# A change to a kernel

A Trainium2 kernel in raw Bass. Each change is traced through the code before it is run; then its result is given, and at the end why.

## The inputs

From the reference program:

~~~python
kernel_name = 'mk_adj_resnorm_d4_adj_r2_9ef2d0'
~~~

The reference program's inputs, by name, type and shape:

~~~text
x: float32 [5120, 64]
adj: float32 [5120, 5120]
L0_gnn_W_u: float32 [64, 64]
L0_gnn_diag_u: float32 [2048]
L0_gnn_par_u: float32 [2]
L0_gnn_W_i: float32 [64, 64]
L0_gnn_diag_i: float32 [3072]
L0_gnn_par_i: float32 [2]
L0_gnn_ln_gamma: float32 [64]
L0_gnn_ln_beta: float32 [64]
L1_gnn_W: float32 [64, 64]
L1_gnn_b: float32 [64]
L2_gnn_t: float32 [1]
L3_gnn_weight: float32 [64, 64]
L3_gnn_bias: float32 [64]
~~~

## The kernel

This version passes the check below. Parts that the changes do not touch are left out, as marked.

~~~python
from contextlib import ExitStack
import concourse.bass as bass
from concourse import mybir
P = 128
F32 = mybir.dt.float32
F32R = mybir.dt.float32r
BF16 = mybir.dt.bfloat16
I16 = mybir.dt.int16
FP8 = mybir.dt.float8e4
U8 = mybir.dt.uint8
ALU = mybir.AluOpType
ACT = mybir.ActivationFunctionType
AX_X = mybir.AxisListType.X
BANK = 512
LN_EPS = 1e-5
F_CONST, B_CONST, R_CONST = 1.0, 0.1, 0.01
MAX_NEIGH = 100
STEP = 128.0
W_UNIT = 2.0 ** (127 - MAX_NEIGH)
def resnorm_kernel(nc, x, adj, W_u, diag_u, par_u, W_i, diag_i, par_i, gamma, beta, W1, b1, W3, b3, out):
    N, F = x.shape
    K = N // P
    JP = 2
    PW = JP * P
    NP = N // PW
    KU = diag_u.shape[0] // P
    GK = 4
    NG = K // GK
    NS = K // 2
    BACK = 4
    SQRT_SLOT = 8
    P2_SLOT = NS // 2
    NB = 5
    KB = K // NB
    RW = KB * P
    MS = RW // PW
# ... lines 37 to 40 left out
    mask_d = nc.dram_tensor("mask_t", [NP, NB, P, JP * RW], U8, kind="Internal").ap()
    ctx = ExitStack()
    with ctx:
        def sb(name, shape, dt=F32):
            return ctx.enter_context(nc.sbuf_tensor(name, shape, dt))
        def sem(name):
            return ctx.enter_context(nc.semaphore(name))
        xa = sb("xa", [P, K, F])
        xb = sb("xb", [P, K, F])
# ... lines 50 to 52 left out
        mask = nat[:, :, :].rearrange("p k c -> p (k c)").bitcast(FP8).rearrange("p (j r) -> p j r", j=K)
        hT = sb("hT", [P, NB * BANK])
        mstage = [hT[:, m * BANK:(m + 1) * BANK].bitcast(FP8) for m in range(NB)]
        xT = [sb(f"xT{i}", [P, KB // 2, P]) for i in range(2)]
        hg = [sb(f"hg{i}", [P, KB, F]) for i in range(2)]
        junk = sb("junk", [P, KB, F])
# ... lines 59 to 62 left out
        wr = [[sb(f"wr{c}{i}", [P, BANK], F32R) for i in range(2)] for c in range(2)]
        wbits = [[at[0][:, 0, (2 * c + i) * BANK:(2 * c + i) * BANK + BANK // 2].bitcast(I16) for i in range(2)]
                 for c in range(2)]
        W2 = sb("W2", [P, 4, P])
        ident = sb("ident", [P, P])
        center = sb("center", [P, P])
        upto = sb("upto", [P, P], BF16)
        rest = sb("rest", [P, P], BF16)
        rows = sb("rows", [P, 4, F])
        par = sb("par", [P, 4])
# ... lines 73 to 75 left out
        dinv = sb("dinv", [P, K])
        sm = sb("sm", [P, 7, K])
        hacc = ctx.enter_context(nc.psum_tensor("hacc", [P, NB * BANK], F32))
        tacc = ctx.enter_context(nc.psum_tensor("tacc", [P, BANK], F32))
        turn = [ctx.enter_context(nc.psum_tensor(f"turn{i}", [P, BANK], F32)) for i in range(2)]
        in_small = sem("in_small")
        made_zero = sem("made_zero")
        consts = sem("consts")
# ... lines 84 to 97 left out
        cen_ready = sem("cen_ready")
        sq_ready = sem("sq_ready")
# ... lines 100 to 102 left out
        chain = sem("chain")
        hT_ready = [sem(f"hT_ready{s}") for s in range(2)]
        h_back = [sem(f"h_back{s}") for s in range(2)]
        h_read = [sem(f"h_read{s}") for s in range(2)]
        x_ready = [sem(f"x_ready{s}") for s in range(3)]
        xt_done = [sem(f"xt_done{s}") for s in range(3)]
        xT_ready = [sem(f"xT_ready{s}") for s in range(3)]
        xw_done = [sem(f"xw_done{s}") for s in range(3)]
        v_ready = [sem(f"v_ready{s}") for s in range(3)]
        dg_done = sem("dg_done")
        cnt_done = sem("cnt_done")
        bits_ready = [sem(f"bits_ready{c}") for c in range(2)]
        w_ready = [sem(f"w_ready{c}") for c in range(2)]
        w_used = sem("w_used")
        oT_ready = [sem(f"oT_ready{c}") for c in range(2)]
        o_back = sem("o_back")
        y_ready = sem("y_ready")
        passed = {nc.sync: sem("passed_sp"), nc.tensor: sem("passed_pe")}
        NVARS0, NVARS1 = 1 + 2 * NB, NP + NB
        cnt = [hacc[:, b * BANK:(b + 1) * BANK] for b in (4, 3)]
        acc = [hacc[:, b * BANK:(b + 1) * BANK] for b in (2, 1)]
        FINISH, FSTEPS, FROOT = 4, 8, 5
        def order(s):
            return list(range(NB)) if s == 0 else list(range(NB - 1, -1, -1))
        block = ctx.enter_context(nc.Block())
        def wait_alone(eng, semaphore, value):
            eng.wait_ge(semaphore, value)
            eng.sem_inc(passed[eng], 1)
        @block.sync
        def _(sp):
            sp.dma_start(xa[:, :, :], x_d).then_inc(in_small, 16)
            sp.dma_start(dg[0:KU, :], diag_u.rearrange("(k p) -> k p", p=P)).then_inc(in_small, 16)
            sp.dma_start(dg[KU:K, :], diag_i.rearrange("(k p) -> k p", p=P)).then_inc(in_small, 16)
            for i, v in enumerate((par_u, par_i)):
                sp.dma_start(par[:, 2 * i:2 * i + 2], v.rearrange("(a n) -> a n", a=1).broadcast_to([P, 2])).then_inc(in_small, 16)
            for i, v in enumerate((gamma, beta, b1, b3)):
                sp.dma_start(rows[:, i, :], v.rearrange("(a n) -> a n", a=1).broadcast_to([P, F])).then_inc(in_small, 16)
            sp.wait_ge(made_zero, 1)
            for i, w in enumerate((W_u, W_i, W1, W3)):
                for h in range(2):
                    sp.dma_start(W2[h * F:(h + 1) * F, i, h * F:(h + 1) * F], w).then_inc(in_small, 16)
            def load(column, grp):
                sp.dma_start(nat[:, GK * grp:GK * (grp + 1), :],
                             adj_d[:, GK * grp:GK * (grp + 1), bass.ds(column, PW)]).then_inc(nat_in[grp], 16)
            def store_mask(p, m):
                sp.dma_start(mask_d[bass.ds(p, 1), m, :, :].rearrange("a p c -> p (a c)"),
                             mstage[m].bitcast(U8)).then_inc(mask_out[m], 16)
            def load_group(s, p, grp, column):
                sp.wait_ge(nat_used[s], p * NG + grp + 1)
                load(column, grp)
# ... lines 153 to 168 left out
            def load_mask(r, q):
                lo = NP - 4 * (q + 1)
                sp.dma_start(mask.bitcast(U8)[:, 2 * lo:2 * lo + 8, :].rearrange("p (n j) r -> p n (j r)", j=JP),
                             mask_d[lo:lo + 4, bass.ds(r, 1), :, :].rearrange("n a p c -> p (n a) c")).then_inc(mask_in[q], 16)
# ... lines 173 to 186 left out
        def _(pool):
# ... lines 188 to 193 left out
            pool.affine_select(out=ident[:, :], in_=ident[:, :], compare_op=ALU.not_equal, fill=1.0,
                               base=0, pattern=[[-1, P]], channel_multiplier=1).then_inc(consts, 1)
            pool.affine_select(out=upto[:, :], in_=upto[:, :], compare_op=ALU.is_ge, fill=0.0,
                               base=0, pattern=[[-1, P]], channel_multiplier=1).then_inc(consts, 1)
            pool.affine_select(out=rest[:, :], in_=rest[:, :], compare_op=ALU.is_ge, fill=0.0,
                               base=0, pattern=[[1, P]], channel_multiplier=-1).then_inc(consts, 1)
            pool.wait_ge(consts, 7)
            pool.memset(center[0:F, F:P], 0.0).then_inc(consts, 1)
            pool.memset(center[F:P, 0:F], 0.0).then_inc(consts, 1)
            pool.wait_ge(consts, 9)
            pool.affine_select(out=center[:, :], in_=center[:, :], compare_op=ALU.not_equal, fill=1.0 - 1.0 / F,
                               base=0, pattern=[[-1, P]], channel_multiplier=1).then_inc(consts, 1)
            pool.affine_select(out=upto[:, :], in_=upto[:, :], compare_op=ALU.not_equal, fill=STEP * MAX_NEIGH,
                               base=0, pattern=[[-1, P]], channel_multiplier=1).then_inc(consts, 1)
            pool.affine_select(out=rest[:, :], in_=rest[:, :], compare_op=ALU.not_equal,
                               fill=-STEP * (MAX_NEIGH + 1),
                               base=0, pattern=[[-1, P]], channel_multiplier=1).then_inc(consts, 1)
            pool.wait_ge(x_ready[0], NB)
            pool.tensor_scalar(xb[:, :, :], xa[:, :, :], 2.0, None, ALU.mult).then_inc(u_ready, 1)
            pool.wait_ge(u_ready, 1)
            pool.tensor_tensor(xb[:, :, :], xb[:, :, :],
                               rows[:, 1, :].rearrange("p (a f) -> p a f", a=1).broadcast_to([P, K, F]),
                               ALU.add).then_inc(u_ready, 1)
            pool.wait_ge(xt_done[2], NB)
            pool.tensor_tensor(xb[:, :, :], xb[:, :, :],
                               rows[:, 3, :].rearrange("p (a f) -> p a f", a=1).broadcast_to([P, K, F]),
                               ALU.add).then_inc(xb3_ready, 1)
        @block.tensor
        def _(pe):
            mm = nc.tensor.matmul
            def turned(dst, src):
                return mm(dst, src, ident[0:src.shape[0], 0:src.shape[0]], start=True, stop=True, is_transpose=True)
            def project(n, i, b, src, weight):
                pe.wait_ge(x_ready[n], NB if n == 0 else i + 1)
                for q in range(KB // 2):
                    k = b * KB + 2 * q
                    last = turned(hacc[:, b * BANK + q * P:b * BANK + (q + 1) * P], src[:, k:k + 2, :].rearrange("p k f -> p (k f)"))
                last.then_inc(xt_done[n], 1)
                pe.wait_ge(xT_ready[n], i + 1)
                for q in range(KB // 2):
                    last = mm(hacc[:, b * BANK + q * P:b * BANK + (q + 1) * P], xT[i % 2][:, q, :],
                              W2[:, weight, :], start=True, stop=True)
                last.then_inc(xw_done[n], 1)
            def first_product(s, p, k):
                h = k % 2
                return mm(tacc[h * F:(h + 1) * F, 0:PW], ez[:, k, :], nat[:, k, :],
                          start=(k < 2), stop=(k >= K - 2), skip_group_check=True)
            def second_product(s, which, n, first, last_panel=False):
                c, j = n // JP, n % JP
                for h in range(2):
                    last = mm(hacc[h * F:(h + 1) * F, c * BANK:(c + 1) * BANK], tv[which][:, j, :],
                              at[which][:, j, (2 * c + h) * BANK:(2 * c + h + 1) * BANK],
                              start=(first and j == 0), stop=(last_panel and j == JP - 1), skip_group_check=True)
                return last
            def buf(s, par_):
                return par_ if s == 0 else 1 - par_
            def back(s, p, par_):
                pe.wait_ge(tT_ready[s], p)
                for j in range(JP):
                    last = turned(turn[(par_ + BACK) % 2][:, j * P:(j + 1) * P], tT[:, j * P:(j + 1) * P])
                last.then_inc(back_done[s], 1)
            def slot(s, p, par_, q, first, transposes, second_first):
                idx = q + (q >= BACK)
                if q == BACK and not first:
                    if transposes:
                        pe.wait_ge(at_ready[s], p * NS + BACK - 2 + 1)
                    back(s, p, par_)
                if q % 2 == 0:
                    pe.wait_ge(nat_in[q // 2], 16 * (p + 1) if s == 0 else 16 * (p + NP))
                if transposes:
                    if idx == BACK + 2 and not first:
                        pe.wait_ge(back_read[s], p)
                    elif idx == BACK + 2:
                        pe.wait_ge(at_ready[s], BACK - 2 + 1)
                    elif not (first and q < 2):
                        prev = p * NS + (q - 2 if q < BACK or q > BACK + 1 else q - 1)
                        pe.wait_ge(at_ready[s], prev + 1)
                    bank = turn[(par_ + idx) % 2]
                    for kk in range(2):
                        for j in range(JP):
                            last = turned(bank[:, j * PW + kk * P:j * PW + (kk + 1) * P],
                                          nat[:, 2 * q + kk, j * P:(j + 1) * P])
                    last.then_inc(tr_done[s], 1)
                if first and q % (KB // 2) == 0:
                    pe.wait_ge(v_ready[s], q // (KB // 2) + 1)
                if q == 0 and not first:
                    pe.wait_ge(tT_ready[s], p)
                for kk in range(2):
                    last = first_product(s, p, 2 * q + kk)
                if q % 2 == 1:
                    last.then_inc(nat_used[s], 1)
                if q == P2_SLOT and not first:
                    pe.wait_ge(tv_ready[s], p)
                if q >= P2_SLOT and not first:
                    second_product(s, (buf(s, par_) + 1) % 2, q - P2_SLOT, second_first)
            def panel(s, p, par_, transposes=True, second_first=False):
                for q in range(NS):
                    slot(s, p, par_, q, False, transposes, second_first)
            def panels(s):
                panel(s, 1, 1, s == 0, True)
                if s == 1:
                    pe.sem_inc(tr_done[s], 2 * NS)
                with pe.Fori(1, NP // 2) as h:
                    panel(s, 2 * h, 0)
                    panel(s, 2 * h + 1, 1)
                pe.wait_ge(at_ready[s], NP * NS)
                back(s, NP, 0)
                pe.wait_ge(tv_ready[s], NP)
                banks = order(s)
                for i, c in enumerate(banks):
                    for j in range(JP):
                        last = second_product(s, buf(s, 1), c * JP + j, False, True)
                    last.then_inc(bank_done[s], 1)
                    if i in (1, 2):
                        turn_group(s, i - 1)
            def turn_group(s, i):
                c = order(s)[i]
                pe.wait_ge(hT_ready[s], i + 1)
                if i >= 2:
                    pe.wait_ge(h_read[s], i - 1)
                for q in range(4):
                    src = hT[:, c * BANK + q * P:c * BANK + (q + 1) * P]
                    dst = turn[i % 2][:, q * P:(q + 1) * P]
                    last = mm(dst, src, center[:, :], start=True, stop=True) if s == 0 else turned(dst, src)
                last.then_inc(h_back[s], 1)
            pe.wait_ge(in_small, 16 * 17)
            pe.wait_ge(consts, 12)
            turned(tacc[:, 0:K], dg[:, :]).then_inc(dg_done, 1)
            for b in range(NB):
                project(0, b, b, xa, 0 if b * KB < KU else 1)
            for q in range(NS):
                slot(0, 0, 0, q, True, True, False)
            panels(0)
# ... lines 327 to 339 left out
                project(2, i, order(1)[i], xb, 3)
            def weigh(r, n):
                for c in range(2):
                    pe.wait_ge(w_ready[c], r * K + n + 1)
                    last = mm(acc[c], s2[:, K - 1 - n, :], wr[c][n % 2][:, :], start=(n == 0), stop=(n == K - 1),
                              skip_group_check=True)
                last.then_inc(w_used, 1)
            def turn_out(r):
                for c in range(2):
                    pe.wait_ge(oT_ready[c], r + 1)
                    for q in range(4):
                        last = turned(turn[c][:, q * P:(q + 1) * P], hT[:, c * BANK + q * P:c * BANK + (q + 1) * P])
                    last.then_inc(o_back, 1)
            def row_group(r, first):
                for n in range(K):
                    j = K - 1 - n
                    if n % 8 == 0:
                        wait_alone(pe, mask_in[n // 8], r * 16 + 16)
                    for c in range(2):
                        mm(cnt[c], upto[:, :], mask[:, j, c * BANK:(c + 1) * BANK], start=(n == 0),
                           stop=False, skip_group_check=True).then_inc(cnt_done, 1)
                    if n == 1 and not first:
                        turn_out(r - 1)
                    if n == 1 and first:
                        pe.wait_ge(v_ready[2], NB)
                    if n > 0:
                        weigh(r, n - 1)
                    for c in range(2):
                        wait_alone(pe, bits_ready[c], r * K + n + 1)
                        if n < K - 1:
                            mm(cnt[c], rest[:, :], mask[:, j, c * BANK:(c + 1) * BANK], start=False,
                               stop=False, skip_group_check=True)
                weigh(r, K - 1)
            pe.wait_ge(v_ready[2], 2)
            row_group(0, True)
            with pe.Fori(1, NB) as r:
# ... lines 376 to 378 left out
        def _(act):
            copy = ACT.Copy
            def root(i, at_, n):
                act.wait_ge(var_ready, i + 1)
                nc.scalar.activation(sm[:, 3, at_:at_ + n], sm[:, 2, at_:at_ + n], ACT.Sqrt).then_inc(sd_ready, 1)
            def squares(i, semaphore, value, src, at_):
                act.wait_ge(semaphore, value)
                if i:
                    act.wait_ge(sq_ready, i)
                for k in range(KB):
                    last = nc.scalar.activation(junk[:, k, :], src[:, k, :], ACT.Square,
                                                accum_out=sm[:, 1, at_ + k:at_ + k + 1])
                last.then_inc(sq_ready, 1)
            def project(n, i, b):
                act.wait_ge(xt_done[n], i + 1)
                nc.scalar.activation(xT[i % 2][:, :, :].rearrange("p q i -> p (q i)"),
                                     hacc[:, b * BANK:(b + 1) * BANK], copy).then_inc(xT_ready[n], 1)
            def panel(s, p, par_, first, reused):
                for q in range(NS):
                    idx = q + (q >= BACK)
                    if q == 0 and reused and s == 0:
                        act.wait_ge(mask_made, (p - 1) * NB)
                    act.wait_ge(tr_done[s], p * NS + q + 1)
                    nc.scalar.activation(at[par_ if s == 0 else 1 - par_][:, :, q * PW:(q + 1) * PW],
                                         turn[(par_ + idx) % 2][:, :].rearrange("p (j c) -> p j c", j=JP),
                                         copy).then_inc(at_ready[s], 1)
                    if q == SQRT_SLOT and s == 1 and not first:
                        root(NVARS0 + p - 1, 0, JP)
            def bank_out(s, i):
                c = order(s)[i]
                act.wait_ge(bank_done[s], i + 1)
                nc.scalar.activation(hT[:, c * BANK:(c + 1) * BANK], hacc[:, c * BANK:(c + 1) * BANK],
                                     copy).then_inc(hT_ready[s], 1)
            for b in range(NB):
                project(0, b, b)
# ... lines 414 to 419 left out
            for m in range(NB):
                act.wait_ge(mask_out[m], 16 * NP)
            bank_out(0, 0)
            bank_out(0, 1)
            for t in range(NB + 2):
                if t >= 2:
                    project(1, t - 2, t - 2)
                if 1 <= t <= NB:
                    squares(2 * t - 1, cen_ready, t, hg[(t - 1) % 2], (t - 1) * KB)
                if t < NB:
                    squares(2 * t, h_read[0], t + 1, hg[t % 2], t * KB)
                if 1 <= t <= NB:
                    root(1 + 2 * t - 1, (t - 1) * KB, KB)
                if t < NB:
                    root(1 + 2 * t, t * KB, KB)
                if t + 2 < NB:
                    bank_out(0, t + 2)
            act.wait_ge(mask_made, NP * NB)
            act.sem_inc(at_ready[1], 2 * NS)
            root(NVARS0, 0, JP)
# ... lines 440 to 443 left out
            bank_out(1, 0)
            bank_out(1, 1)
            for t in range(NB + 1):
                if t >= 1:
                    project(2, t - 1, order(1)[t - 1])
                if t < NB:
                    squares(2 * NB + t, cen_ready, NB + t + 1, hg[t % 2], order(1)[t] * KB)
                    root(NVARS0 + NP + t, order(1)[t] * KB, KB)
                if t + 2 < NB:
                    bank_out(1, t + 2)
            def row_group(r, first):
                for n in range(K):
                    act.wait_ge(cnt_done, (r * K + n) * 2 + 1)
                    nc.scalar.activation(wbits[0][n % 2], cnt[0], ACT.Relu).then_inc(bits_ready[0], 1)
                    act.wait_ge(bits_ready[0], r * K + n + 1)
                    nc.scalar.activation(wr[0][n % 2][:, :], wbits[0][n % 2].bitcast(BF16), copy).then_inc(w_ready[0], 1)
                    for c in range(2):
                        if n == FINISH + 16 * c + 2 * FROOT and not first:
                            root(NVARS0 + NVARS1 + 2 * (r - 1) + c, c * KB // 2, KB // 2)
                act.wait_ge(w_used, r * K + K)
                nc.scalar.activation(hT[:, 0:BANK], acc[0], copy).then_inc(oT_ready[0], 1)
            row_group(0, True)
            with act.Fori(1, NB) as r:
# ... lines 467 to 470 left out
        def _(dve):
            V = nc.vector
            done = [0]
            def link(ins):
                done[0] = done[0] + 1
                ins.then_inc(chain, 1)
                dve.wait_ge(chain, done[0])
            def over_f(col, n):
                return col.rearrange("p (n a) -> p n a", a=1).broadcast_to([P, n, F])
            def over_n(row, n):
                return row.rearrange("p (a f) -> p a f", a=1).broadcast_to([P, n, F])
            def inverse_root(i, at_, n):
                v, sd, r0, u = (sm[:, c, at_:at_ + n] for c in (2, 3, 4, 5))
                dve.wait_ge(sd_ready, i + 1)
                link(V.reciprocal(r0, sd))
                link(V.tensor_tensor(u, r0, r0, ALU.mult))
                link(V.tensor_tensor(u, u, v, ALU.mult))
                link(V.tensor_scalar(u, u, -0.5, 1.5, ALU.mult, ALU.add))
                link(V.tensor_tensor(u, u, r0, ALU.mult))
                return u
            def less_mean(src, at_, n):
                mean = sm[:, 0, at_:at_ + n]
                link(V.tensor_reduce(mean, src, AX_X, ALU.add))
                link(V.tensor_scalar(mean, mean, 1.0 / F, None, ALU.mult))
                return V.tensor_tensor(src, src, over_f(mean, n), ALU.subtract)
            def variance(at_, n):
                V.tensor_scalar(sm[:, 2, at_:at_ + n], sm[:, 1, at_:at_ + n], 1.0 / F, LN_EPS,
                                ALU.mult, ALU.add).then_inc(var_ready, 1)
            dve.wait_ge(in_small, 16 * 17)
            link(V.tensor_tensor(sm[:, 6, 0:1], par[:, 0:1], par[:, 1:2], ALU.mult))
            link(V.tensor_tensor(sm[:, 6, 1:2], par[:, 2:3], par[:, 3:4], ALU.mult))
            dve.wait_ge(dg_done, 1)
            link(V.tensor_scalar(g[:, 0:KU], tacc[:, 0:KU], sm[:, 6, 0:1], None, ALU.mult))
            V.tensor_scalar(g[:, KU:K], tacc[:, KU:K], sm[:, 6, 1:2], None, ALU.mult).then_inc(x_ready[0], NB)
            dve.wait_ge(x_ready[0], NB)
            def group(t, b):
                return t[:, b * KB:(b + 1) * KB, :]
            def bank(b):
                return hacc[:, b * BANK:(b + 1) * BANK].rearrange("p (n f) -> p n f", n=KB)
            for b in range(NB):
                dve.wait_ge(xw_done[0], b + 1)
                if b >= 2:
                    dve.wait_ge(v_ready[0], b - 1)
                link(V.tensor_tensor(hg[b % 2][:, :, :], bank(b), over_f(g[:, b * KB:(b + 1) * KB], KB), ALU.mult))
                V.tensor_tensor(group(ez, b), hg[b % 2][:, :, :], group(xa, b), ALU.add).then_inc(v_ready[0], 1)
            def take(s, p):
                dve.wait_ge(nat_used[s], (p + 1) * NG)
                return V.tensor_copy(tT[:, :], tacc[:, 0:PW]).then_inc(tT_ready[s], 1)
            def halves(par_):
                return turn[(par_ + BACK) % 2][:, 0:PW].rearrange("p (j h f) -> p j f h", j=JP, h=2)
            def masks(p, par_, m, first):
                rows_ = slice(m * RW, (m + 1) * RW)
                dve.wait_ge(at_ready[0], p * NS + MS * (m + 1))
                if not first:
                    dve.wait_ge(mask_out[m], p * 16)
                V.tensor_reduce(degp[:, bass.ds(p * JP, JP), m], at[par_][:, :, rows_], AX_X, ALU.add)
                V.tensor_scalar(mstage[m].rearrange("p (j r) -> p j r", j=JP), at[par_][:, :, rows_], 0.0, None,
                                ALU.not_equal, saturate=False).then_inc(mask_made, 1)
            def panel0(p, par_, first):
                if not first:
                    dve.wait_ge(back_done[0], p)
                    V.tensor_reduce(tv[1 - par_][:, :, :], halves(par_), AX_X, ALU.add).then_inc(tv_ready[0], 1)
                for m in range(NB - 1):
                    masks(p, par_, m, first)
                take(0, p)
                masks(p, par_, NB - 1, first)
# ... lines 537 to 541 left out
            dve.wait_ge(back_done[0], NP)
            V.tensor_reduce(tv[1][:, :, :], halves(0), AX_X, ALU.add).then_inc(tv_ready[0], 1)
            dve.wait_ge(mask_made, NP * NB)
            link(V.tensor_reduce(sm[:, 0, :], degp[:, :, :], AX_X, ALU.add))
            link(V.tensor_scalar(sm[:, 0, :], sm[:, 0, :], 1.0, None, ALU.add))
            link(V.tensor_scalar(sm[:, 1, :], sm[:, 0, :], 0.0, None, ALU.is_gt))
            V.tensor_scalar(sm[:, 2, :], sm[:, 0, :], 2.0 ** -100, None, ALU.max).then_inc(var_ready, 1)
            u = inverse_root(0, 0, K)
            link(V.tensor_tensor(dinv[:, :], u, sm[:, 1, :], ALU.mult))
            def turned_group(s, i):
                dve.wait_ge(h_back[s], i + 1)
                return turn[i % 2][:, :].rearrange("p (q h f) -> p h q f", q=4, h=2)
            def by_half(t):
                return t.rearrange("p (h q) f -> p h q f", h=2)
            def first_norm_ends(b):
                w = hg[b % 2][:, :, :]
                u = inverse_root(1 + 2 * b, b * KB, KB)
                link(V.tensor_tensor(w, w, over_f(u, KB), ALU.mult))
                link(V.tensor_tensor(w, w, over_n(rows[:, 0, :], KB), ALU.mult))
                link(V.tensor_tensor(w, w, group(xb, b), ALU.add))
                less_mean(w, b * KB, KB).then_inc(cen_ready, 1)
            def first_norm_starts(b):
                src = turned_group(0, b)
                if b >= 2:
                    dve.wait_ge(x_ready[1], b - 1)
                V.tensor_copy(by_half(hg[b % 2][:, :, :]), src).then_inc(h_read[0], 1)
            def make_z(b):
                dve.wait_ge(xw_done[1], b + 1)
                V.tensor_tensor(group(ez, b), bank(b), over_f(dinv[:, b * KB:(b + 1) * KB], KB),
                                ALU.mult).then_inc(v_ready[1], 1)
            dve.wait_ge(u_ready, 2)
            for t in range(NB + 2):
                if 1 <= t <= NB:
                    first_norm_ends(t - 1)
                if t < NB:
                    first_norm_starts(t)
                if t >= 2:
                    make_z(t - 2)
                if 1 <= t <= NB:
                    dve.wait_ge(sq_ready, 2 * t)
                    variance((t - 1) * KB, KB)
                if t < NB:
                    dve.wait_ge(sq_ready, 2 * t + 1)
                    variance(t * KB, KB)
                if 1 <= t <= NB:
                    b = t - 1
                    u = inverse_root(2 + 2 * b, b * KB, KB)
                    V.tensor_tensor(group(xb, b), hg[b % 2][:, :, :], over_f(u, KB), ALU.mult).then_inc(x_ready[1], 1)
            def x2_of(p, par_, column_block):
                y, sq = cy, cc
                dve.wait_ge(back_done[1], p)
                blk = bass.ds(column_block, JP)
                V.tensor_reduce(y, halves(par_), AX_X, ALU.add).then_inc(back_read[1], 1)
                dve.wait_ge(back_read[1], p)
                link(V.tensor_tensor(y, y, ez[:, blk, :], ALU.add))
                link(V.tensor_tensor(y, y, over_f(dinv[:, blk], JP), ALU.mult))
                link(V.tensor_tensor(y, y, over_n(rows[:, 2, :], JP), ALU.add))
                link(V.scalar_tensor_tensor(y, y, 0.0, xb[:, blk, :], ALU.max, ALU.add))
                link(less_mean(y, 0, JP))
                link(V.tensor_tensor(sq, y, y, ALU.mult))
                link(V.tensor_reduce(sm[:, 1, 0:JP], sq, AX_X, ALU.add))
                variance(0, JP)
                u = inverse_root(NVARS0 + p - 1, 0, JP)
                dst = tv[par_][:, :, :]
                V.tensor_tensor(dst, y, over_f(u, JP), ALU.mult).then_inc(tv_ready[1], 1)
                dve.wait_ge(tv_ready[1], p)
                V.tensor_copy(xa[:, blk, :], dst)
                link(V.tensor_scalar(sq, dst, -B_CONST, F_CONST, ALU.mult, ALU.add))
                link(V.tensor_tensor(xb[:, blk, :], sq, dst, ALU.add))
            X2_LINKS = 4 + 3 + 2 + 5 + 2
            take(1, 0)
            x2_of(1, 1, (NP - 1) * JP)
            take(1, 1)
# ... lines 615 to 627 left out
            def x3_starts(i):
# ... lines 629 to 631 left out
                src = turned_group(1, i)
                if i >= 2:
                    dve.wait_ge(x_ready[2], i - 1)
                V.tensor_tensor(by_half(w), src, by_half(group(xa, b)), ALU.mult).then_inc(h_read[1], 1)
                dve.wait_ge(h_read[1], i + 1)
                link(V.tensor_reduce(outer, w, AX_X, ALU.add))
                link(V.tensor_scalar(outer, outer, R_CONST, None, ALU.mult))
                link(V.tensor_tensor(w, group(xb, b), over_f(outer, KB), ALU.subtract))
                less_mean(w, b * KB, KB).then_inc(cen_ready, 1)
            def x3_ends(i):
                b = order(1)[i]
                u = inverse_root(NVARS0 + NP + i, b * KB, KB)
                V.tensor_tensor(group(xb, b), hg[i % 2][:, :, :], over_f(u, KB), ALU.mult).then_inc(x_ready[2], 1)
            def make_s(i):
                b = order(1)[i]
                dve.wait_ge(xw_done[2], i + 1)
                high, low = group(s2, b)[:, :, 0:F], group(s2, b)[:, :, F:2 * F]
                link(V.tensor_scalar(high, bank(b), W_UNIT, None, ALU.mult))
                V.scalar_tensor_tensor(low, bank(b), W_UNIT, high.bitcast(F32), ALU.mult, ALU.subtract).then_inc(v_ready[2], 1)
            for t in range(NB + 1):
                if t >= 1:
# ... lines 653 to 657 left out
                if t < NB:
                    dve.wait_ge(sq_ready, 2 * NB + t + 1)
                    variance(order(1)[t] * KB, KB)
            HK = KB // 2
            def finish(r, c, i):
# ... lines 663 to 682 left out
                elif i == 7:
                    V.tensor_tensor(xa[:, blk, :], o, over_f(sm[:, 5, c * HK:(c + 1) * HK], HK),
                                    ALU.mult).then_inc(y_ready, 1)
                    dve.wait_ge(y_ready, r * 2 + c + 1)
            FINISH_LINKS = 2 * (1 + 1 + 2 + 1 + 1 + 1 + 5)
            def row_group(r, first):
                for n in range(K):
                    dve.wait_ge(cnt_done, (r * K + n) * 2 + 2)
                    V.tensor_scalar(wbits[1][n % 2], cnt[1], 0.0, None, ALU.max).then_inc(bits_ready[1], 1)
                    dve.wait_ge(bits_ready[1], r * K + n + 1)
                    V.tensor_copy(wr[1][n % 2][:, :], wbits[1][n % 2].bitcast(BF16)).then_inc(w_ready[1], 1)
                    for c in range(2):
                        i, odd = divmod(n - FINISH - 16 * c, 2)
                        if not first and not odd and 0 <= i < FSTEPS:
                            finish(r - 1, c, i)
                dve.wait_ge(w_used, r * K + K)
                V.tensor_copy(hT[:, BANK:2 * BANK], acc[1]).then_inc(oT_ready[1], 1)
            row_group(0, True)
            dve.wait_ge(xb3_ready, 1)
# ... lines 702 to 709 left out
_INS = ['x', 'adj', 'L0_gnn_W_u', 'L0_gnn_diag_u', 'L0_gnn_par_u', 'L0_gnn_W_i', 'L0_gnn_diag_i', 'L0_gnn_par_i',
        'L0_gnn_ln_gamma', 'L0_gnn_ln_beta', 'L1_gnn_W', 'L1_gnn_b', 'L3_gnn_weight', 'L3_gnn_bias']
def kernel(**inputs):
# ... lines 713 to 718 left out
    for name in _INS:
        a = _np.ascontiguousarray(inputs[name])
        arrays[f"in_{name}"] = a
        args.append(nc.dram_tensor(f"in_{name}", a.shape, _mybir.dt.from_np(a.dtype), kind="ExternalInput").ap())
    shape = inputs['x'].shape
    args.append(nc.dram_tensor("out_x", shape, F32, kind="ExternalOutput").ap())
# ... lines 725 to 728 left out
~~~

## The check

Each version is built for the chip and then run in the instruction-level simulator with its race detector on. The run must end, and the outputs must be finite and agree with the reference within bounds. A version can fail by a data race, a semaphore race, a deadlock, NaN or inf, wrong values, a read of memory that it has not written, or a refusal by the build. The simulator fills memory that was never written with NaN and refuses most reads of bytes that still belong to an earlier tile.

## Change 1, to the kernel above

~~~diff
--- before.py
+++ after.py
@@ -66,6 +66,7 @@
         W2 = sb("W2", [P, 4, P])
         ident = sb("ident", [P, P])
         center = sb("center", [P, P])
+        centerg = sb("centerg", [P, P])
         upto = sb("upto", [P, P], BF16)
         rest = sb("rest", [P, P], BF16)
         rows = sb("rows", [P, 4, F])
@@ -103,7 +104,9 @@
         chain = sem("chain")
         hT_ready = [sem(f"hT_ready{s}") for s in range(2)]
         h_back = [sem(f"h_back{s}") for s in range(2)]
-        h_read = [sem(f"h_read{s}") for s in range(2)]
+        h_read = sem("h_read")
+        hg_back = sem("hg_back")
+        centerg_ready = sem("centerg_ready")
         x_ready = [sem(f"x_ready{s}") for s in range(3)]
         xt_done = [sem(f"xt_done{s}") for s in range(3)]
         xT_ready = [sem(f"xT_ready{s}") for s in range(3)]
@@ -111,14 +114,14 @@
         v_ready = [sem(f"v_ready{s}") for s in range(3)]
         dg_done = sem("dg_done")
         cnt_done = sem("cnt_done")
-        bits_ready = [sem(f"bits_ready{c}") for c in range(2)]
-        w_ready = [sem(f"w_ready{c}") for c in range(2)]
+        bits_ready = sem("bits_ready")
+        w_ready = sem("w_ready")
         w_used = sem("w_used")
         oT_ready = [sem(f"oT_ready{c}") for c in range(2)]
         o_back = sem("o_back")
         y_ready = sem("y_ready")
         passed = {nc.sync: sem("passed_sp"), nc.tensor: sem("passed_pe")}
-        NVARS0, NVARS1 = 1 + 2 * NB, NP + NB
+        NVARS0, NVARS1 = 1 + NB + 1, NP + NB
         cnt = [hacc[:, b * BANK:(b + 1) * BANK] for b in (4, 3)]
         acc = [hacc[:, b * BANK:(b + 1) * BANK] for b in (2, 1)]
         FINISH, FSTEPS, FROOT = 4, 8, 5
@@ -224,11 +227,15 @@
             def turned(dst, src):
                 return mm(dst, src, ident[0:src.shape[0], 0:src.shape[0]], start=True, stop=True, is_transpose=True)
             def project(n, i, b, src, weight):
+                turn_x(n, i, b, src)
+                project_x(n, i, b, weight)
+            def turn_x(n, i, b, src):
                 pe.wait_ge(x_ready[n], NB if n == 0 else i + 1)
                 for q in range(KB // 2):
                     k = b * KB + 2 * q
                     last = turned(hacc[:, b * BANK + q * P:b * BANK + (q + 1) * P], src[:, k:k + 2, :].rearrange("p k f -> p (k f)"))
                 last.then_inc(xt_done[n], 1)
+            def project_x(n, i, b, weight):
                 pe.wait_ge(xT_ready[n], i + 1)
                 for q in range(KB // 2):
                     last = mm(hacc[:, b * BANK + q * P:b * BANK + (q + 1) * P], xT[i % 2][:, q, :],
@@ -310,17 +317,26 @@
                 c = order(s)[i]
                 pe.wait_ge(hT_ready[s], i + 1)
                 if i >= 2:
-                    pe.wait_ge(h_read[s], i - 1)
+                    pe.wait_ge(*((sq_ready, 2 * (i - 2) + 1) if s == 0 else (h_read, i - 1)))
                 for q in range(4):
                     src = hT[:, c * BANK + q * P:c * BANK + (q + 1) * P]
                     dst = turn[i % 2][:, q * P:(q + 1) * P]
                     last = mm(dst, src, center[:, :], start=True, stop=True) if s == 0 else turned(dst, src)
                 last.then_inc(h_back[s], 1)
+                if s == 0:
+                    for q in range(4):
+                        last = mm(hacc[:, c * BANK + q * P:c * BANK + (q + 1) * P],
+                                  hT[:, c * BANK + q * P:c * BANK + (q + 1) * P], centerg[:, :], start=True, stop=True)
+                    last.then_inc(hg_back, 1)
             pe.wait_ge(in_small, 16 * 17)
             pe.wait_ge(consts, 12)
             turned(tacc[:, 0:K], dg[:, :]).then_inc(dg_done, 1)
+            turn_x(0, 0, 0, xa)
             for b in range(NB):
-                project(0, b, b, xa, 0 if b * KB < KU else 1)
+                if b + 1 < NB:
+                    turn_x(0, b + 1, b + 1, xa)
+                project_x(0, b, b, 0 if b * KB < KU else 1)
+            pe.wait_ge(centerg_ready, 1)
             for q in range(NS):
                 slot(0, 0, 0, q, True, True, False)
             panels(0)
@@ -340,7 +356,7 @@
                 project(2, i, order(1)[i], xb, 3)
             def weigh(r, n):
                 for c in range(2):
-                    pe.wait_ge(w_ready[c], r * K + n + 1)
+                    pe.wait_ge(w_ready, (r * K + n) * 2 + c + 1)
                     last = mm(acc[c], s2[:, K - 1 - n, :], wr[c][n % 2][:, :], start=(n == 0), stop=(n == K - 1),
                               skip_group_check=True)
                 last.then_inc(w_used, 1)
@@ -356,19 +372,19 @@
                     if n % 8 == 0:
                         wait_alone(pe, mask_in[n // 8], r * 16 + 16)
                     for c in range(2):
-                        mm(cnt[c], upto[:, :], mask[:, j, c * BANK:(c + 1) * BANK], start=(n == 0),
-                           stop=False, skip_group_check=True).then_inc(cnt_done, 1)
+                        cols = slice(c * BANK, (c + 1) * BANK)
+                        if n > 0:
+                            wait_alone(pe, bits_ready, (r * K + n - 1) * 2 + c + 1)
+                            mm(cnt[c], rest[:, :], mask[:, j + 1, cols], start=False, stop=False,
+                               skip_group_check=True)
+                        mm(cnt[c], upto[:, :], mask[:, j, cols], start=(n == 0), stop=False,
+                           skip_group_check=True).then_inc(cnt_done, 1)
                     if n == 1 and not first:
                         turn_out(r - 1)
                     if n == 1 and first:
                         pe.wait_ge(v_ready[2], NB)
                     if n > 0:
                         weigh(r, n - 1)
-                    for c in range(2):
-                        wait_alone(pe, bits_ready[c], r * K + n + 1)
-                        if n < K - 1:
-                            mm(cnt[c], rest[:, :], mask[:, j, c * BANK:(c + 1) * BANK], start=False,
-                               stop=False, skip_group_check=True)
                 weigh(r, K - 1)
             pe.wait_ge(v_ready[2], 2)
             row_group(0, True)
@@ -386,11 +402,14 @@
                 if i:
                     act.wait_ge(sq_ready, i)
                 for k in range(KB):
-                    last = nc.scalar.activation(junk[:, k, :], src[:, k, :], ACT.Square,
+                    last = nc.scalar.activation(junk[:, k, :],
+                                                src[:, k, :] if len(src.shape) == 3 else src[:, k // 4, k % 4, :], ACT.Square,
                                                 accum_out=sm[:, 1, at_ + k:at_ + k + 1])
                 last.then_inc(sq_ready, 1)
             def project(n, i, b):
                 act.wait_ge(xt_done[n], i + 1)
+                if n == 0 and i >= 2:
+                    act.wait_ge(xw_done[0], i - 1)
                 nc.scalar.activation(xT[i % 2][:, :, :].rearrange("p q i -> p (q i)"),
                                      hacc[:, b * BANK:(b + 1) * BANK], copy).then_inc(xT_ready[n], 1)
             def panel(s, p, par_, first, reused):
@@ -422,18 +441,17 @@
             bank_out(0, 0)
             bank_out(0, 1)
             for t in range(NB + 2):
+                if t + 2 < NB:
+                    bank_out(0, t + 2)
+                if t < NB:
+                    squares(2 * t, h_back[0], t + 1,
+                            turn[t % 2][:, :].rearrange("p (q h f) -> p h q f", q=4, h=2), t * KB)
                 if t >= 2:
                     project(1, t - 2, t - 2)
                 if 1 <= t <= NB:
                     squares(2 * t - 1, cen_ready, t, hg[(t - 1) % 2], (t - 1) * KB)
-                if t < NB:
-                    squares(2 * t, h_read[0], t + 1, hg[t % 2], t * KB)
-                if 1 <= t <= NB:
-                    root(1 + 2 * t - 1, (t - 1) * KB, KB)
-                if t < NB:
-                    root(1 + 2 * t, t * KB, KB)
-                if t + 2 < NB:
-                    bank_out(0, t + 2)
+                if t <= NB:
+                    root(1 + t, max(t - 1, 0) * KB, (1 if t in (0, NB) else 2) * KB)
             act.wait_ge(mask_made, NP * NB)
             act.sem_inc(at_ready[1], 2 * NS)
             root(NVARS0, 0, JP)
@@ -444,19 +462,18 @@
             bank_out(1, 0)
             bank_out(1, 1)
             for t in range(NB + 1):
+                if t + 2 < NB:
+                    bank_out(1, t + 2)
                 if t >= 1:
                     project(2, t - 1, order(1)[t - 1])
                 if t < NB:
                     squares(2 * NB + t, cen_ready, NB + t + 1, hg[t % 2], order(1)[t] * KB)
                     root(NVARS0 + NP + t, order(1)[t] * KB, KB)
-                if t + 2 < NB:
-                    bank_out(1, t + 2)
             def row_group(r, first):
                 for n in range(K):
-                    act.wait_ge(cnt_done, (r * K + n) * 2 + 1)
-                    nc.scalar.activation(wbits[0][n % 2], cnt[0], ACT.Relu).then_inc(bits_ready[0], 1)
-                    act.wait_ge(bits_ready[0], r * K + n + 1)
-                    nc.scalar.activation(wr[0][n % 2][:, :], wbits[0][n % 2].bitcast(BF16), copy).then_inc(w_ready[0], 1)
+                    for c in range(2):
+                        act.wait_ge(cnt_done, (r * K + n) * 2 + c + 1)
+                        nc.scalar.activation(wbits[c][n % 2], cnt[c], ACT.Relu).then_inc(bits_ready, 1)
                     for c in range(2):
                         if n == FINISH + 16 * c + 2 * FROOT and not first:
                             root(NVARS0 + NVARS1 + 2 * (r - 1) + c, c * KB // 2, KB // 2)
@@ -483,10 +500,9 @@
                 v, sd, r0, u = (sm[:, c, at_:at_ + n] for c in (2, 3, 4, 5))
                 dve.wait_ge(sd_ready, i + 1)
                 link(V.reciprocal(r0, sd))
-                link(V.tensor_tensor(u, r0, r0, ALU.mult))
+                link(V.scalar_tensor_tensor(u, r0, -0.5, r0, ALU.mult, ALU.mult))
                 link(V.tensor_tensor(u, u, v, ALU.mult))
-                link(V.tensor_scalar(u, u, -0.5, 1.5, ALU.mult, ALU.add))
-                link(V.tensor_tensor(u, u, r0, ALU.mult))
+                link(V.scalar_tensor_tensor(u, u, 1.5, r0, ALU.add, ALU.mult))
                 return u
             def less_mean(src, at_, n):
                 mean = sm[:, 0, at_:at_ + n]
@@ -497,6 +513,9 @@
                 V.tensor_scalar(sm[:, 2, at_:at_ + n], sm[:, 1, at_:at_ + n], 1.0 / F, LN_EPS,
                                 ALU.mult, ALU.add).then_inc(var_ready, 1)
             dve.wait_ge(in_small, 16 * 17)
+            dve.wait_ge(consts, 12)
+            V.tensor_tensor(centerg[:, :].rearrange("p (n f) -> p n f", n=2), center[:, :].rearrange("p (n f) -> p n f", n=2),
+                            over_n(rows[:, 0, :], 2), ALU.mult).then_inc(centerg_ready, 1)
             link(V.tensor_tensor(sm[:, 6, 0:1], par[:, 0:1], par[:, 1:2], ALU.mult))
             link(V.tensor_tensor(sm[:, 6, 1:2], par[:, 2:3], par[:, 3:4], ALU.mult))
             dve.wait_ge(dg_done, 1)
@@ -555,38 +574,35 @@
                 return t.rearrange("p (h q) f -> p h q f", h=2)
             def first_norm_ends(b):
                 w = hg[b % 2][:, :, :]
-                u = inverse_root(1 + 2 * b, b * KB, KB)
-                link(V.tensor_tensor(w, w, over_f(u, KB), ALU.mult))
-                link(V.tensor_tensor(w, w, over_n(rows[:, 0, :], KB), ALU.mult))
+                u = sm[:, 5, b * KB:(b + 1) * KB]
+                dve.wait_ge(hg_back, b + 1)
+                if b >= 2:
+                    dve.wait_ge(x_ready[1], b - 1)
+                for h in range(2):
+                    src = bank(b).rearrange("p (q h) f -> p h q f", h=2)[:, h, :, :]
+                    ins = V.tensor_tensor(w[:, 4 * h:4 * h + 4, :], src, over_f(u[:, 4 * h:4 * h + 4], 4), ALU.mult)
+                link(ins)
                 link(V.tensor_tensor(w, w, group(xb, b), ALU.add))
                 less_mean(w, b * KB, KB).then_inc(cen_ready, 1)
-            def first_norm_starts(b):
-                src = turned_group(0, b)
-                if b >= 2:
-                    dve.wait_ge(x_ready[1], b - 1)
-                V.tensor_copy(by_half(hg[b % 2][:, :, :]), src).then_inc(h_read[0], 1)
             def make_z(b):
                 dve.wait_ge(xw_done[1], b + 1)
                 V.tensor_tensor(group(ez, b), bank(b), over_f(dinv[:, b * KB:(b + 1) * KB], KB),
                                 ALU.mult).then_inc(v_ready[1], 1)
             dve.wait_ge(u_ready, 2)
             for t in range(NB + 2):
+                lo, n = max(t - 1, 0) * KB, (1 if t in (0, NB) else 2) * KB
                 if 1 <= t <= NB:
                     first_norm_ends(t - 1)
-                if t < NB:
-                    first_norm_starts(t)
                 if t >= 2:
                     make_z(t - 2)
-                if 1 <= t <= NB:
-                    dve.wait_ge(sq_ready, 2 * t)
-                    variance((t - 1) * KB, KB)
-                if t < NB:
-                    dve.wait_ge(sq_ready, 2 * t + 1)
-                    variance(t * KB, KB)
+                if t <= NB:
+                    dve.wait_ge(sq_ready, min(2 * t + 1, 2 * NB))
+                    variance(lo, n)
+                    inverse_root(1 + t, lo, n)
                 if 1 <= t <= NB:
                     b = t - 1
-                    u = inverse_root(2 + 2 * b, b * KB, KB)
-                    V.tensor_tensor(group(xb, b), hg[b % 2][:, :, :], over_f(u, KB), ALU.mult).then_inc(x_ready[1], 1)
+                    V.tensor_tensor(group(xb, b), hg[b % 2][:, :, :], over_f(sm[:, 5, b * KB:(b + 1) * KB], KB),
+                                    ALU.mult).then_inc(x_ready[1], 1)
             def x2_of(p, par_, column_block):
                 y, sq = cy, cc
                 dve.wait_ge(back_done[1], p)
@@ -608,7 +624,7 @@
                 V.tensor_copy(xa[:, blk, :], dst)
                 link(V.tensor_scalar(sq, dst, -B_CONST, F_CONST, ALU.mult, ALU.add))
                 link(V.tensor_tensor(xb[:, blk, :], sq, dst, ALU.add))
-            X2_LINKS = 4 + 3 + 2 + 5 + 2
+            X2_LINKS = 4 + 3 + 2 + 4 + 2
             take(1, 0)
             x2_of(1, 1, (NP - 1) * JP)
             take(1, 1)
@@ -632,8 +648,8 @@
                 src = turned_group(1, i)
                 if i >= 2:
                     dve.wait_ge(x_ready[2], i - 1)
-                V.tensor_tensor(by_half(w), src, by_half(group(xa, b)), ALU.mult).then_inc(h_read[1], 1)
-                dve.wait_ge(h_read[1], i + 1)
+                V.tensor_tensor(by_half(w), src, by_half(group(xa, b)), ALU.mult).then_inc(h_read, 1)
+                dve.wait_ge(h_read, i + 1)
                 link(V.tensor_reduce(outer, w, AX_X, ALU.add))
                 link(V.tensor_scalar(outer, outer, R_CONST, None, ALU.mult))
                 link(V.tensor_tensor(w, group(xb, b), over_f(outer, KB), ALU.subtract))
@@ -684,13 +700,12 @@
                     V.tensor_tensor(xa[:, blk, :], o, over_f(sm[:, 5, c * HK:(c + 1) * HK], HK),
                                     ALU.mult).then_inc(y_ready, 1)
                     dve.wait_ge(y_ready, r * 2 + c + 1)
-            FINISH_LINKS = 2 * (1 + 1 + 2 + 1 + 1 + 1 + 5)
+            FINISH_LINKS = 2 * (1 + 1 + 2 + 1 + 1 + 1 + 4)
             def row_group(r, first):
                 for n in range(K):
-                    dve.wait_ge(cnt_done, (r * K + n) * 2 + 2)
-                    V.tensor_scalar(wbits[1][n % 2], cnt[1], 0.0, None, ALU.max).then_inc(bits_ready[1], 1)
-                    dve.wait_ge(bits_ready[1], r * K + n + 1)
-                    V.tensor_copy(wr[1][n % 2][:, :], wbits[1][n % 2].bitcast(BF16)).then_inc(w_ready[1], 1)
+                    for c in range(2):
+                        dve.wait_ge(bits_ready, (r * K + n) * 2 + c + 1)
+                        V.tensor_copy(wr[c][n % 2][:, :], wbits[c][n % 2].bitcast(BF16)).then_inc(w_ready, 1)
                     for c in range(2):
                         i, odd = divmod(n - FINISH - 16 * c, 2)
                         if not first and not odd and 0 <= i < FSTEPS:
~~~

### Trace

1. The hunks, in order:
 - `centerg` is a new SBUF tile `[P, P]`, 512 bytes per partition.
 - `h_read`, `bits_ready` and `w_ready` become single semaphores; `hg_back` and `centerg_ready` are added. `NVARS0` goes from 11 to 7.
 - PE `project` splits into `turn_x` and `project_x`; pass 0 is software-pipelined over the hacc banks.
 - `turn_group` with s=0 waits on `sq_ready` and adds products with `centerg` into hacc bank c.
 - PE `row_group` moves the `rest` product to the next trip.
 - ACT `squares` accepts a 4-D source; `project` gains an `xw_done[0]` wait; the norm loop is reordered and its roots merged.
 - ACT takes both Relu steps and DVE both copies.
 - DVE `inverse_root` shrinks to four links, `centerg` is built, and the first norm reads hacc. `X2_LINKS` and `FINISH_LINKS` drop to match.

2. Sizes. A bank of 512 holds KB*F floats and KB//2 blocks of P, so KB=8, F=64, K=40, NB=5, NS=20, NP=20. The tile growth is small.

3. `centerg`: is it written before it is read? DVE waits `in_small` 16*17 (1+2+2+4+8 = 17 loads) and `consts` 12, then writes all 128 columns as 2 by 64 and increments `centerg_ready`. PE runs `pe.wait_ge(centerg_ready, 1)` before any panel. Pool reaches `consts` 12 without needing DVE. All inputs are SBUF, start at partition 0. Ordered.

4. Pipelined pass 0. PE issues turn 0, turn 1, product 0, turn 2, product 1, and so on. ACT writes `xT[i % 2]` for i=2 after `xw_done[0] >= 1`, so product 0 has finished with xT[0]. For i=4 it needs 3, so product 2 has finished. Each product overwrites its hacc bank after `xT_ready[n] >= i + 1`, when ACT has read it. DVE reads that bank after `xw_done[0]`. No fault here.

5. `inverse_root`: (r0*-0.5)*r0, times v, then (u+1.5)*r0. This equals the old r0*(1.5-0.5*v*r0*r0). Links go from 5 to 4, and both link constants fall accordingly.

6. First norm, values. The matmul gives hT slice transposed times `centerg`, the centred rows times gamma. Bank column q*128+h*64+f is read as `"p (q h) f -> p h q f"` into groups 4h+q, the order that `by_half` used. ACT has read the bank into hT (`hT_ready`) before PE overwrites it. DVE waits `hg_back`. The layout agrees.

7. `sm[:, 1, 0:8]`: who orders its new writer? The old `squares(0, h_read[0], ...)` waited for a DVE copy issued after `link(V.tensor_tensor(dinv[:, :], u, sm[:, 1, :], ALU.mult))`. The new one waits `h_back[0] >= 1`, a PE increment. PE gets there from `tv_ready[0] >= NP`, `bank_done` and `hT_ready[0]`; DVE increments `tv_ready[0]` before the degree chain. Among the printed lines nothing tells ACT that the dinv read is over. Some ACT lines before this loop are left out, including where `root(0, ...)` stands. On the printed lines this is an unordered write after read; on a typical schedule the short dinv chain probably ends first.

8. The ACT norm loop by hand. `squares` still begins with
 `act.wait_ge(semaphore, value)` and `if i: act.wait_ge(sq_ready, i)`,
 and ends with one `then_inc(sq_ready, 1)`. The index i is therefore also the number of earlier calls that must have finished.
 - t=0: `bank_out(0, 2)`, then `squares(0, ...)`: no own wait, `sq_ready` becomes 1. Then `root(1, 0, 8)`. DVE's `min(2*0+1, 10) = 1` is met, so it proceeds through variance and the root.
 - t=1: `bank_out(0, 3)`, then `squares(2, h_back[0], 2, turn[1], 8)`. `h_back[0]` reaches 2. Next comes `act.wait_ge(sq_ready, 2)`, but `sq_ready` stands at 1.

9. Can anything else supply the second increment? The printed code increments `sq_ready` only in `squares`, on ACT. The call meant to be number 1, `squares(2 * t - 1, cen_ready, t, ...)`, now stands after `squares(2 * t, ...)` in the same trip, behind the blocked wait. In the old order the calls were 0, then 1, 2, then 3, 4, so each wait was already covered. The new order is 0, then 2, 1. ACT's instruction stream cannot pass its own wait.
 Could an earlier unseen call have raised the count? The passing code's `squares(0)` and DVE's `sq_ready` counts (2*t and 2*t + 1) start from zero, so an earlier increment would have broken their meaning.

10. Who else stops? DVE finishes `first_norm_ends(0)` and increments `cen_ready`, then waits `sq_ready >= 3`. PE passes `turn_group(0, 2)` with `sq_ready >= 1`, but `turn_group(0, 3)` needs 3. SP's later transfers cannot release ACT. No engine has an increment left that frees it.

11. The remaining places, briefly. The `rest` product uses `mask[:, j + 1, cols]` on the next trip, after `bits_ready` (r*K+n-1)*2+c+1; for n=39 the last `rest` product was skipped before and still is. DVE's copies wait on ACT's `bits_ready` in c order, and `weigh` waits `w_ready` in the same order. For `wbits` reuse two trips on, `cnt_done` for trip n comes after `weigh(n-2)`, issued earlier on PE and itself waiting on `w_ready`; matmuls complete in program order by the Trainium skill's TensorE page. So the copies out of that slot are over. `finish` is left out in part.

12. Weighing. Two faults remain. The unordered write of `sm[:, 1, 0:8]` is met at t=0, but partly rests on unseen ACT lines and on how it is reported. The self-wait at t=1 holds on every schedule: ACT waits for `sq_ready` 2, which only its own later instruction would bring. The forecast is that the run stops there without finishing, with a race report as the alternative.

Verdict before the run: it deadlocks (chance of passing: 3 in 100).

### Result

The version failed with a data race.

~~~text
RaceCondition: Single-core race (core 0)
WRITE(sm) without proper synchronization with prior op READ(sm) which is DVE instruction #264, but this WRITE is only synchronized with DVE instructions through #259.
Prior Instruction I-5016 : DVE TensorTensor wait:S[chain]>=15 out=[dt.float32@dinv_set:[[40, 128], [1, 40]]] in=[dt.float32@sm_set+200:[[280, 128], [1, 40]], dt.float32@sm_set+40:[[280, 128], [1, 40]]] op=AluOpType.mult  update:S[chain]++1
Current Instruction I-3700 : ACT Activation wait:S[h_back0]>=1 out=[dt.float32@junk_set:[[512, 128], [1, 64]], dt.float32@sm_set+40:[[280, 128], [1, 1]]] in=[dt.float32@turn0_set:[[512, 128], [1, 64]], 0, 1, 0] func=ActivationFunctionType.Square 
~~~

## Trying a fix

Step 7 found it: the message's READ of `sm_set+40`, DVE #264, is the `dinv` product; its WRITE is `squares(0, h_back[0], ...)`, synchronized only through #259. ACT needs that read's completion, once before the loop. Steps 8 and 9's hidden self-wait is mended by renumbering both calls.

~~~diff
--- before.py
+++ after.py
@@ -108,4 +108,5 @@
         hg_back = sem("hg_back")
         centerg_ready = sem("centerg_ready")
+        dinv_ready = sem("dinv_ready")
         x_ready = [sem(f"x_ready{s}") for s in range(3)]
         xt_done = [sem(f"xt_done{s}") for s in range(3)]
@@ -441,14 +442,15 @@
             bank_out(0, 0)
             bank_out(0, 1)
+            act.wait_ge(dinv_ready, 1)
             for t in range(NB + 2):
                 if t + 2 < NB:
                     bank_out(0, t + 2)
                 if t < NB:
-                    squares(2 * t, h_back[0], t + 1,
+                    squares(max(2 * t - 1, 0), h_back[0], t + 1,
                             turn[t % 2][:, :].rearrange("p (q h f) -> p h q f", q=4, h=2), t * KB)
                 if t >= 2:
                     project(1, t - 2, t - 2)
                 if 1 <= t <= NB:
-                    squares(2 * t - 1, cen_ready, t, hg[(t - 1) % 2], (t - 1) * KB)
+                    squares(min(2 * t, 2 * NB - 1), cen_ready, t, hg[(t - 1) % 2], (t - 1) * KB)
                 if t <= NB:
                     root(1 + t, max(t - 1, 0) * KB, (1 if t in (0, NB) else 2) * KB)
@@ -567,5 +569,6 @@
             V.tensor_scalar(sm[:, 2, :], sm[:, 0, :], 2.0 ** -100, None, ALU.max).then_inc(var_ready, 1)
             u = inverse_root(0, 0, K)
-            link(V.tensor_tensor(dinv[:, :], u, sm[:, 1, :], ALU.mult))
+            V.tensor_tensor(dinv[:, :], u, sm[:, 1, :], ALU.mult).then_inc(dinv_ready, 1)
+            dve.wait_ge(dinv_ready, 1)
             def turned_group(s, i):
                 dve.wait_ge(h_back[s], i + 1)
~~~

`dinv_ready` completes after the read, so every later square is ordered behind it. The calls now wait for 0, 1, 2 up to 9 in issue order, and DVE's targets 1, 3, 5, 7, 9, 10 still fit. PE's odd targets cover its `turn` readers. The remaining risk is left-out code: PE's order of `turn_group` and `project(1, ...)`, and SP's mask reloads against the delayed `rest` product. Passing is likelier than not. Chance of passing: 70 in 100.

The patched version passed the check.

The run confirms that the patched version as a whole passes; it was not run on a chip. The new wait cures the race by real ordering. The renumbering went in with it, so neither hunk is proven alone. Placed before the loop, the wait also holds back `bank_out(0, 2)`; it could stand just before the first `squares`. PE's targets 3 and 5 still ask for one square more than the `turn` readers need.

## Why change 1 failed

The deciding rule, from the Trainium skill's architecture page, is that engines meet only through semaphores. Before the change the first square waited for `h_read[0]`. DVE incremented it in `first_norm_starts`, after waiting for its own dinv product, so the wait for moved data also protected the scratch row. The change deleted that function.

A chip could therefore multiply a sum of squares into `dinv` in place of the flag; whether its timing would do so is not run.

The trace in hindsight. Step 7 found the exact pair, yet step 12 said that it "partly rests on unseen ACT lines" and ranked it below the self-wait with "The self-wait at t=1 holds on every schedule". Its forecast that the run stops at the self-wait was false; the race report was only its alternative. The detector judges ordering, and the first square at t=0 comes before the self-wait at t=1. The hope that an unseen `root(0, ...)` might order the pair fails too: the `var_ready` increment that it awaits precedes `inverse_root(0, 0, K)`, hence the read. The message agrees: five DVE instructions before #264 is #259, the `ALU.max` step that increments `var_ready`.

The second fault, steps 8 to 10, stands by the code, though no run showed it: the race stopped the first simulation, and the patched version no longer has the self-wait.

To carry over. When a change replaces a wait on one engine's increment with another engine's, list every earlier access by the first engine that the old wait also ordered, including scratch rows unrelated to the moved data. Under a race detector, rank an unordered pair by when its second access is reached, not by likely timing.
